# A change to a kernel

A Trainium2 kernel in raw Bass. Each change is traced through the code before it is run; then its result is given, and at the end why.

## The inputs

From the reference program:

~~~python
kernel_name = 'mk_adaln_ffn_d2_seqx_r8_380e8b'
~~~

The reference program's inputs, by name, type and shape:

~~~text
x: float32 [128, 32, 512]
cond_128: float32 [128, 128]
fside_S_0: float32 [32]
L0_cond_W0: float32 [128, 128]
L0_cond_b0: float32 [128]
L0_cond_W1: float32 [128, 128]
L0_cond_b1: float32 [128]
L0_cond_W2: float32 [128, 8]
L0_cond_b2: float32 [8]
L0_cond_weight: float32 [8, 32, 32, 1]
L0_cond_bias_k: float32 [8, 32]
L0_ffn_W_base: float32 [512, 512]
L0_ffn_b_base: float32 [512]
L0_ffn_lora_A: float32 [16, 8, 512]
L0_ffn_lora_B: float32 [16, 512, 8]
L0_ffn_router_W: float32 [16, 512]
L0_ffn_router_b: float32 [16]
L0_ffn_domain_prior: float32 [16]
L0_ffn_active: int32 [4]
L1_cond_weight: float32 [32, 8, 9]
L1_cond_c_weight: float32 [32, 128]
L1_ffn_base_W: float32 [512, 512]
L1_ffn_gate_W: float32 [28, 512]
L1_ffn_lora_A: float32 [28, 8, 512]
L1_ffn_lora_B: float32 [28, 512, 8]
~~~

## The kernel

This version passes the check below. Parts that the changes do not touch are left out, as marked.

~~~python
import numpy as np
import concourse.bass as bass
from concourse import mybir
from contextlib import ExitStack
P = 128
BATCH, CH, D = 128, 32, 512
BT = P // CH
NT = BATCH // BT
HC = D // P
NPH, NQ = 4, D // 4
GROUPS, GC, TAPS = 4, 8, 9
CG = BT * GROUPS
WIN = 12
KIM = WIN * GC
NQP = NQ + 2
E0, ACT0, R = 16, 4, 8
L0N = ACT0 * R
Z0N = L0N + ACT0
E1 = 28
L1N = E1 * R
H1N = L1N + E1
HB = L1N // 2
K1 = HB + 1
K0 = 3 * L0N + 5
MK = 8
SCALING = 2.0
EPS = 1e-12
UNROLL, LAG = 4, 2
C_COND, C_W0, C_W1, C_W2, C_B2, C_B0, C_B1, C_FS, C_CW = 0, 128, 256, 384, 392, 400, 401, 402, 403
C_END = C_CW + CH
class Tile:
# ... lines 32 to 35 left out
    def n(self):
        return self.c if self.i is None else self.i * UNROLL + self.c
    def mod(self, m):
        return self.c % m
    def over(self, m):
        return self.c // m if self.i is None else self.i * (UNROLL // m) + self.c // m
    def live(self):
        return self.i is not None or 0 <= self.c < NT
def steps(engine, step, first, last, loop_from, loops):
    for c in range(first, loop_from):
        step(Tile(None, c))
    with engine.Fori(0, loops) as i:
        for u in range(UNROLL):
            step(Tile(i, loop_from + u))
    for c in range(loop_from + loops * UNROLL, last + 1):
        step(Tile(None, c))
def build(nc, x, pack, kw, experts, router, active, b_base, w0, w1, a1, b1, wc, out):
# ... lines 53 to 57 left out
    with ctx:
        def sb(name, shape, dt=f32):
            return ctx.enter_context(nc.sbuf_tensor(name, shape, dt))
        def pb(name):
            return ctx.enter_context(nc.psum_tensor(name, [P, 512], f32))
        def sem(name):
            return ctx.enter_context(nc.semaphore(name))
        scratch = nc.dram_tensor("x1_scratch", (NT, P, NPH, NQP), f32, kind="Internal").ap()
        pack_sb = sb("pack_sb", [P, C_END])
        kw_sb = sb("kw_sb", [BT * MK, CH + 1, P])
        exp_sb = sb("exp_sb", [P, 2, D])
# ... lines 69 to 90 stand in the diff
        pick_bias = sb("pick_bias", [1, K0])
        pick_rs1 = sb("pick_rs1", [P, K1], f32r)
        minus_lo_row = sb("minus_lo_row", [P, 1])
        iota_slot = sb("iota_slot", [P, ACT0, R], i32)
# ... lines 95 to 98 left out
        sel = sb("sel", [P, K0])
        sel_r = sb("sel_r", [E0, ACT0])
        mask_c = sb("mask_c", [P, BT])
        mask_t = sb("mask_t", [P, NT])
        m1 = sb("m1", [P, BATCH])
        m2 = sb("m2", [P, BATCH])
        am = sb("am", [P, MK])
# ... lines 106 to 110 left out
        att_m = sb("att_m", [P, BT, MK])
        att_t = sb("att_t", [BT * MK, NT])
        beta0 = sb("beta0", [P, NT])
        beta1 = sb("beta1", [P, NT])
        beta5 = sb("beta5", [P, NT, 5])
        rs0 = sb("rs0", [P, Z0N])
        vcol = sb("vcol", [E0, 1])
        vcol2 = sb("vcol2", [E0, 1])
        vmat = sb("vmat", [E0, P])
        vrow = sb("vrow", [P, ACT0])
# ... lines 121 to 130 stand in the diff
        z0_sum = sb("z0_sum", [P, 1])
        z0_rec = sb("z0_rec", [P, 1])
        alpha = sb("alpha", [P, ACT0])
        g0 = sb("g0", [P, L0N])
        g0s = sb("g0s", [P, K0])
# ... lines 136 to 141 stand in the diff
        top = sb("top", [P, 8])
        top_i = sb("top_i", [P, 8], u32)
# ... lines 144 to 151 left out
        gate = sb("gate", [P, E1])
        g1 = sb("g1", [P, 2, K1])
# ... lines 154 to 161 stand in the diff
        x_loaded = [sem(f"x_loaded{n}") for n in range(4)]
        x1_stored = [sem(f"x1_stored{n}") for n in range(4)]
        win_loaded = [sem(f"win_loaded{n}") for n in range(2)]
        y_stored = [sem(f"y_stored{n}") for n in range(2)]
        zeroed_id, ident_done, ones_done, picks_zeroed = sem("zeroed_id"), sem("ident_done"), sem("ones_done"), sem("picks_zeroed")
        picks_done, iotas_done, mix_zeroed, x1_padded = sem("picks_done"), sem("iotas_done"), sem("mix_zeroed"), sem("x1_padded")
        g1_padded, lomask_0, lomask_1, lomask_2, lomask_done = sem("g1_padded"), sem("lomask_0"), sem("lomask_1"), sem("lomask_2"), sem("lomask_done")
        masks_done, u1_mm, m1_done = sem("masks_done"), sem("u1_mm"), sem("m1_done")
        u2_mm, m2_done = sem("u2_mm"), sem("m2_done")
# ... lines 171 to 180 stand in the diff
        rs0_mm, rs0_done, vlog_done, vcol2_done, vmat_done = sem("rs0_mm"), sem("rs0_done"), sem("vlog_done"), sem("vcol2_done"), sem("vmat_done")
        vrow_mm, vrow_done, z_mul_done, z_add_done = sem("vrow_mm"), sem("vrow_done"), sem("z_mul_done"), sem("z_add_done")
# ... lines 183 to 195 stand in the diff
        g1_tr, g1t_hi_done, g1t_lo_done = sem("g1_tr"), sem("g1t_hi_done"), sem("g1t_lo_done")
# ... lines 197 to 203 stand in the diff
            if t.i is None and t.c < 0:
                return
            eng.wait_ge(semaphore, t.n() + 1)
        def after_dma(eng, semaphores, tile, ahead=0, count=16):
            t = tile + ahead
            if t.i is None and t.c < 0:
                return
            m = len(semaphores)
            eng.wait_ge(semaphores[t.mod(m)], (t.over(m) + 1) * count)
        @block.sync
        def _(sp):
            sp.dma_start(pack_sb[:], pack).then_inc(ld_pack, 16)
            sp.dma_start(act_sb[:], active).then_inc(ld_act, 16)
            sp.dma_start(kw_sb[:], kw.rearrange("k (o p) -> k o p", p=P)).then_inc(ld_kw, 16)
# ... lines 218 to 240 stand in the diff
                if (s + -3).live():
                    v = s + -3
                    after(sp, y_done, v)
                    sp.dma_start(out_v[v.n()], y_sb[:, v.mod(2), :]).then_inc(y_stored[v.mod(2)], 16)
                if s.live():
                    after(sp, x1_done, s)
                    sp.dma_start(scratch[s.n()], x1[:, s.mod(4)]).then_inc(x1_stored[s.mod(4)], 16)
# ... lines 248 to 251 left out
        def _(pool):
# ... lines 253 to 259 left out
            pool.memset(minus_lo_row[:], 0.0).then_inc(lomask_0, 1)
            pool.wait_ge(lomask_0, 1)
            pool.memset(minus_lo_row[2 * L0N:3 * L0N], -1.0).then_inc(lomask_1, 1)
            pool.wait_ge(lomask_1, 1)
            pool.affine_select(out=minus_lo_row[:], in_=minus_lo_row[:], compare_op=ALU.not_equal, fill=-1.0,
                               base=-(3 * L0N + 2), pattern=[[0, 1]], channel_multiplier=1).then_inc(lomask_2, 1)
# ... lines 266 to 282 stand in the diff
                    after(pool, g0_tr, s, -1)
                    pool.tensor_copy(g0s[:, 3 * L0N:K0], beta5[:, s.n(), :]).then_inc(g0_beta_done, 1)
                if (s + -LAG).live():
                    v = s + -LAG
                    if v.i is None and v.c == 0:
# ... lines 288 to 294 stand in the diff
            act.wait_ge(u1_mm, 1)
            nc.scalar.activation(m1[:], p_c0[:, 0:P], ACT.Gelu, bias=pack_sb[:, C_B0:C_B0 + 1]).then_inc(m1_done, 1)
            act.wait_ge(u2_mm, 1)
            nc.scalar.activation(m2[:], p_c0[:, 0:P], ACT.Gelu, bias=pack_sb[:, C_B1:C_B1 + 1]).then_inc(m2_done, 1)
            act.wait_ge(eps_done, 1)
# ... lines 300 to 352 stand in the diff
                                         accum_out=t_sum[:]).then_inc(t_exp_done, 1)
            steps(act, step, -1, NT + 2, 3, 7)
        @block.vector
        def _(dve):
# ... lines 357 to 374 left out
            V.tensor_tensor(sel_r[:], iota_row[:], act_sb[0:E0, :], ALU.is_equal).then_inc(sel_r_done, 1)
            dve.wait_ge(act8_done, 1)
            dve.wait_ge(sel_zeroed, 1)
            for n in range(3):
                V.tensor_tensor(sel[:, n * L0N:(n + 1) * L0N].rearrange("p (s r) -> p s r", r=R), iota_slot[:],
                                act8[:].unsqueeze(2).to_broadcast([P, ACT0, R]), ALU.is_equal).then_inc(sel_done, 1)
# ... lines 381 to 391 stand in the diff
            V.tensor_scalar(att[:], am_exp[:], am_rec[:], None, ALU.mult).then_inc(att_done, 1)
            dve.wait_ge(att_done, 1)
            dve.wait_ge(masks_done, 2)
# ... lines 395 to 417 stand in the diff
            dve.wait_ge(beta5_hi, 1)
            V.tensor_tensor(beta5[:, :, 1], beta0[:], beta5[:, :, 0], ALU.subtract).then_inc(beta5_lo, 1)
# ... lines 420 to 422 left out
            dve.wait_ge(vlog_done, 1)
            V.tensor_tensor(vmat[:, 0:1], vcol[:], rt_sb[:, D:D + 1], ALU.add).then_inc(vcol2_done, 1)
# ... lines 425 to 433 stand in the diff
            dve.wait_ge(z_mul_done, 1)
            dve.wait_ge(vrow_done, 1)
            V.tensor_tensor(z_add[:, :, L0N:Z0N], z_add[:, :, L0N:Z0N],
# ... lines 437 to 450 stand in the diff
                    V.reciprocal(z0_rec[:], z0_sum[:]).then_inc(z0_rec_done, 1)
# ... lines 452 to 454 left out
                    V.tensor_tensor(g0[:].rearrange("p (s r) -> p s r", r=R), z0[:, 0:L0N].rearrange("p (s r) -> p s r", r=R),
                                    alpha[:].unsqueeze(2).to_broadcast([P, ACT0, R]), ALU.mult).then_inc(g0_done, 1)
                    after(dve, g0_done, s)
                    after(dve, g0_tr, s, -1)
                    V.tensor_copy(g0s[:, 0:3 * L0N].rearrange("p (a n) -> p a n", n=L0N)[:, 0:3:2, :].bitcast(f32r),
# ... lines 460 to 478 stand in the diff
                    after_dma(dve, y_stored, v, -2)
                    V.tensor_tensor(y_sb[:, v.mod(2), :].rearrange("p (q f) -> p f q", f=NPH),
                                    p_y1[:].rearrange("p (f q) -> p f q", f=NPH), x1[:, v.mod(4), :, 1:1 + NQ],
                                    ALU.add).then_inc(y_done, 1)
# ... lines 483 to 502 stand in the diff
                    if v.i is None and v.c == 0:
                        dve.wait_ge(rs1_done, 1)
                        dve.wait_ge(beta1_done, BT)
# ... lines 506 to 537 left out
            steps(dve, step, -1, NT + 2, 3, 7)
# ... lines 539 to 559 stand in the diff
            pe.wait_ge(ld_rt, 16)
            for c in range(HC):
                mm(p_h1[:, c * Z0N:c * Z0N + L0N], exp_sb[:, 0, c * P:(c + 1) * P], sel[:, 0:L0N], start=True, stop=True)
# ... lines 563 to 681 stand in the diff
def lay_out(i):
    f = np.float32
    pack = np.zeros((P, C_END), f)
# ... lines 685 to 691 left out
    pack[:, C_FS] = np.tile(i["fside_S_0"], BT)
# ... lines 693 to 697 left out
    experts = np.stack([i["L0_ffn_lora_A"].reshape(P, D),
                        by_phase(i["L0_ffn_lora_B"].transpose(0, 2, 1).reshape(P, D))], 1)
    router = np.concatenate([i["L0_ffn_router_W"], i["L0_ffn_router_b"][:, None], i["L0_ffn_domain_prior"][:, None]], 1)
    w0 = by_phase(i["L0_ffn_W_base"].T).reshape(HC, P, D).transpose(1, 0, 2)
# ... lines 702 to 713 stand in the diff
        "router": c(router), "active": c(np.broadcast_to(i["L0_ffn_active"], (P, ACT0))),
        "b_base": c(by_phase(i["L0_ffn_b_base"])[None, :]), "w0": c(w0.reshape(P, -1)), "w1": c(w1), "a1": c(a1),
        "b1": c(b1.reshape(HB, -1)), "wc": c(wc.reshape(KIM, -1)),
# ... lines 717 to 728 left out
~~~

## The check

Each version is built for the chip and then run in the instruction-level simulator with its race detector on. The run must end, and the outputs must be finite and agree with the reference within bounds. A version can fail by a data race, a semaphore race, a deadlock, NaN or inf, wrong values, a read of memory that it has not written, or a refusal by the build. The simulator fills memory that was never written with NaN and refuses most reads of bytes that still belong to an earlier tile.

## Change 1, to the kernel above

~~~diff
--- before.py
+++ after.py
@@ -69,22 +69,22 @@
         rt_sb = sb("rt_sb", [E0, D + 2])
         act_sb = sb("act_sb", [P, ACT0], i32)
         bb_sb = sb("bb_sb", [1, D])
-        w_sb = sb("w_sb", [P, 2, HC, D])
+        w0_sb = sb("w0_sb", [P, HC, D])
+        w1_sb = sb("w1_sb", [P, HC, D])
         a1_sb = sb("a1_sb", [P, HC, H1N])
         b1_sb = sb("b1_sb", [HB, 2, D])
         wc_sb = sb("wc_sb", [KIM, GROUPS, NPH * GC])
-        w_hi = sb("w_hi", [P, 2, HC, D], f32r)
-        w_lo = sb("w_lo", [P, 2, HC, D], f32r)
-        a0_hi = sb("a0_hi", [P, HC, Z0N], f32r)
-        a0_lo = sb("a0_lo", [P, HC, Z0N], f32r)
+        w0_hi = sb("w0_hi", [P, HC, Z0N + D], f32r)
+        w0_lo = sb("w0_lo", [P, HC, Z0N + D], f32r)
+        w1_hi = sb("w1_hi", [P, HC, D], f32r)
+        w1_lo = sb("w1_lo", [P, HC, D], f32r)
         a1_hi = sb("a1_hi", [P, HC, H1N], f32r)
         a1_lo = sb("a1_lo", [P, HC, H1N], f32r)
         b0_round = sb("b0_round", [K0, D], f32r)
         b0_stack = sb("b0_stack", [K0, D], f32r)
         b1_hi = sb("b1_hi", [K1, 2, D], f32r)
         b1_lo = sb("b1_lo", [K1, 2, D], f32r)
-        mix_hi = sb("mix_hi", [P, NT, P], f32r)
-        mix_lo = sb("mix_lo", [P, NT, P], f32r)
+        mix = sb("mix", [P, NT, P])
         ident = sb("ident", [P, P])
         ones_r = sb("ones_r", [P, P], f32r)
         pick_rs0 = sb("pick_rs0", [P, K0], f32r)
@@ -121,10 +121,8 @@
         z_add = sb("z_add", [P, NT, Z0N])
         rs1 = sb("rs1", [P, H1N])
         x_sb = sb("x_sb", [P, 4, D])
-        x_hi = sb("x_hi", [P, 2, D], f32r)
-        x_lo = sb("x_lo", [P, 2, D], f32r)
-        c0_hi = sb("c0_hi", [P, D], f32r)
-        c0_lo = sb("c0_lo", [P, D], f32r)
+        c0_hi = sb("c0_hi", [P, 2, D], f32r)
+        c0_lo = sb("c0_lo", [P, 2, D], f32r)
         z0 = sb("z0", [P, Z0N])
         z0_nmax = sb("z0_nmax", [P, 1])
         z0_exp = sb("z0_exp", [P, ACT0])
@@ -136,6 +134,7 @@
         g0t = sb("g0t", [K0, P], f32r)
         x1 = sb("x1", [P, 4, NPH, NQP])
         win = sb("win", [KIM, 2, CG, NQ])
+        cv = sb("cv", [P, D])
         c1_hi = sb("c1_hi", [P, NPH, P], f32r)
         c1_lo = sb("c1_lo", [P, NPH, P], f32r)
         h1 = sb("h1", [P, H1N])
@@ -154,8 +153,12 @@
         g1t_hi = sb("g1t_hi", [K1, 2, P], f32r)
         g1t_lo = sb("g1t_lo", [K1, 2, P], f32r)
         y_sb = sb("y_sb", [P, 2, D])
-        p_c0, p_y0, p_z0, p_g0 = pb("p_c0"), pb("p_y0"), pb("p_z0"), pb("p_g0")
-        p_c1, p_y1, p_h1, p_g1 = pb("p_c1"), pb("p_y1"), pb("p_h1"), pb("p_g1")
+        p_c0, p_y0a, p_y0b, p_g = pb("p_c0"), pb("p_y0a"), pb("p_y0b"), pb("p_g")
+        p_cv, p_c1, p_h1, p_y1 = pb("p_cv"), pb("p_c1"), pb("p_h1"), pb("p_y1")
+        p_g1t = p_g[0:K1, 0:2 * P].rearrange("p (a n) -> p a n", a=2)
+        p_g0t = p_g[0:K0, 2 * P:3 * P]
+        NY = D // 2
+        p_y0 = (p_y0a[:, Z0N:Z0N + NY], p_y0b[:, 0:NY])
         ld_pack, ld_kw, ld_exp, ld_rt = sem("ld_pack"), sem("ld_kw"), sem("ld_exp"), sem("ld_rt")
         ld_act, ld_bb, ld_w0, ld_w1 = sem("ld_act"), sem("ld_bb"), sem("ld_w0"), sem("ld_w1")
         ld_a1, ld_b1, ld_wc = sem("ld_a1"), sem("ld_b1"), sem("ld_wc")
@@ -171,10 +174,11 @@
         am_mm, am_done, am_max_done, am_exp_done = sem("am_mm"), sem("am_done"), sem("am_max_done"), sem("am_exp_done")
         am_rec_done, att_done, att_m_done, att_t_mm, att_t_done = sem("am_rec_done"), sem("att_done"), sem("att_m_done"), sem("att_t_mm"), sem("att_t_done")
         beta1_mm, beta1_done, beta0_mm, beta0_done = sem("beta1_mm"), sem("beta1_done"), sem("beta0_mm"), sem("beta0_done")
-        mix_mm, mix_hi_done, mix_lo_done = sem("mix_mm"), sem("mix_hi_done"), sem("mix_lo_done")
+        mix_mm, mix_a_done, mix_b_done = sem("mix_mm"), sem("mix_a_done"), sem("mix_b_done")
         iota_e_done, act8_done, sel_zeroed, sel_done, sel_r_done = sem("iota_e_done"), sem("act8_done"), sem("sel_zeroed"), sem("sel_done"), sem("sel_r_done")
         a0_mm, a0_hi_done, a0_lo_done = sem("a0_mm"), sem("a0_hi_done"), sem("a0_lo_done")
-        w_hi_done, w_lo_done = sem("w_hi_done"), sem("w_lo_done")
+        w0_hi_done, w0_lo_done = sem("w0_hi_done"), sem("w0_lo_done")
+        w1_hi_done, w1_lo_done = sem("w1_hi_done"), sem("w1_lo_done")
         a1_hi_done, a1_lo_done = sem("a1_hi_done"), sem("a1_lo_done")
         b0_mm, b0_round_done, b0_done = sem("b0_mm"), sem("b0_round_done"), sem("b0_done")
         b1_mm, b1_hi_done, b1_lo_done = sem("b1_mm"), sem("b1_hi_done"), sem("b1_lo_done")
@@ -183,13 +187,13 @@
         rs1_mm, rs1_done = sem("rs1_mm"), sem("rs1_done")
         beta5_ones, beta5_hi, beta5_lo, beta5_done = sem("beta5_ones"), sem("beta5_hi"), sem("beta5_lo"), sem("beta5_done")
         eps_done = sem("eps_done")
-        x_hi_done, x_lo_done = sem("x_hi_done"), sem("x_lo_done")
+        cv_mm, cv_done = sem("cv_mm"), sem("cv_done")
         c0_mm, c0_hi_done, c0_lo_done = sem("c0_mm"), sem("c0_hi_done"), sem("c0_lo_done")
         z0_mm, z0_done, z0_nmax_done, z0_exp_done = sem("z0_mm"), sem("z0_done"), sem("z0_nmax_done"), sem("z0_exp_done")
         z0_rec_done, alpha_done, g0_done, g0_hi_done = sem("z0_rec_done"), sem("alpha_done"), sem("g0_done"), sem("g0_hi_done")
         g0_lo_done, g0_beta_done = sem("g0_lo_done"), sem("g0_beta_done")
         g0_tr, g0t_done, y0_mm, x1_done = sem("g0_tr"), sem("g0t_done"), sem("y0_mm"), sem("x1_done")
-        c1_mm, c1_hi_done, c1_lo_done = sem("c1_mm"), sem("c1_hi_done"), sem("c1_lo_done")
+        c1_tr, c1_hi_done, c1_lo_done = sem("c1_tr"), sem("c1_hi_done"), sem("c1_lo_done")
         h1_mm, logits_done, h1_done, top_done, top_i_done, ntop_done = sem("h1_mm"), sem("logits_done"), sem("h1_done"), sem("top_done"), sem("top_i_done"), sem("ntop_done")
         top_f_done, t_exp_done, t_rec_done, prob_done = sem("top_f_done"), sem("t_exp_done"), sem("t_rec_done"), sem("prob_done")
         gate_a_done, gate_b_done, gate_done, g1_done, g1_beta_done = sem("gate_a_done"), sem("gate_b_done"), sem("gate_done"), sem("g1_done"), sem("g1_beta_done")
@@ -197,7 +201,7 @@
         y1_mm, y_done = sem("y1_mm"), sem("y_done")
         x_v = x.rearrange("(t b) c h -> t (b c) h", b=BT)
         out_v = out.rearrange("(t b) c h -> t (b c) h", b=BT)
-        scr_w = scratch
+        windows = scratch.rearrange("t (a i) f q -> t (i f) a q", i=GC)
         block = ctx.enter_context(nc.Block())
         def after(eng, semaphore, tile, ahead=0):
             t = tile + ahead
@@ -218,23 +222,21 @@
             sp.dma_start(x_sb[:, 0, :], x_v[0]).then_inc(x_loaded[0], 16)
             sp.dma_start(exp_sb[:], experts.rearrange("p (a d) -> p a d", a=2)).then_inc(ld_exp, 16)
             sp.dma_start(rt_sb[:], router).then_inc(ld_rt, 16)
-            sp.dma_start(w_sb[:, 0], w0.rearrange("p (c d) -> p c d", c=HC)).then_inc(ld_w0, 16)
+            sp.dma_start(w0_sb[:], w0.rearrange("p (c d) -> p c d", c=HC)).then_inc(ld_w0, 16)
             sp.dma_start(bb_sb[:], b_base).then_inc(ld_bb, 16)
             sp.dma_start(x_sb[:, 1, :], x_v[1]).then_inc(x_loaded[1], 16)
             sp.dma_start(a1_sb[:], a1.rearrange("p (c n) -> p c n", c=HC)).then_inc(ld_a1, 16)
-            sp.dma_start(w_sb[:, 1], w1.rearrange("p (c d) -> p c d", c=HC)).then_inc(ld_w1, 16)
+            sp.dma_start(w1_sb[:], w1.rearrange("p (c d) -> p c d", c=HC)).then_inc(ld_w1, 16)
             sp.dma_start(wc_sb[:], wc.rearrange("k (g n) -> k g n", g=GROUPS)).then_inc(ld_wc, 16)
             sp.dma_start(b1_sb[:], b1.rearrange("p (a d) -> p a d", a=2)).then_inc(ld_b1, 16)
             def step(s):
                 if (s + -1).live():
                     v = s + -1
                     after_dma(sp, x1_stored, v)
-                    after(sp, c1_mm, v, -2)
-                    sv = scratch[v.n()].rearrange("(cg i) f q -> i f cg q", i=GC)
-                    for j in range(3):
-                        for f in range(NPH):
-                            r0 = (j * NPH + f) * GC
-                            sp.dma_start(win[r0:r0 + GC, v.mod(2)], sv[:, f, :, j:j + NQ]).then_inc(win_loaded[v.mod(2)], 16)
+                    after(sp, cv_mm, v, -2)
+                    for j in range(WIN // NPH):
+                        rows = slice(j * NPH * GC, (j + 1) * NPH * GC)
+                        sp.dma_start(win[rows, v.mod(2)], windows[v.n()][:, :, j:j + NQ]).then_inc(win_loaded[v.mod(2)], 16)
                 if (s + 2).live() and (s.i is not None or s.c >= 0):
                     after(sp, x1_done, s, -2)
                     sp.dma_start(x_sb[:, (s + 2).mod(4), :], x_v[(s + 2).n()]).then_inc(x_loaded[(s + 2).mod(4)], 16)
@@ -266,17 +268,11 @@
             pool.wait_ge(lomask_2, 1)
             pool.affine_select(out=minus_lo_row[:], in_=minus_lo_row[:], compare_op=ALU.not_equal, fill=-1.0,
                                base=-(3 * L0N + 4), pattern=[[0, 1]], channel_multiplier=1).then_inc(lomask_done, 1)
-            pool.memset(mix_hi[:].bitcast(f32), 0.0).then_inc(mix_zeroed, 1)
-            pool.memset(mix_lo[:].bitcast(f32), 0.0).then_inc(mix_zeroed, 1)
+            pool.memset(mix[:], 0.0).then_inc(mix_zeroed, 1)
             pool.memset(g1[:, 0, HB:K1], 0.0).then_inc(g1_padded, 1)
             for f in range(2):
                 pool.memset(x1[:, :, :, f * (NQP - 1):f * (NQP - 1) + 1], 0.0).then_inc(x1_padded, 1)
             def step(s):
-                if (s + 1).live():
-                    t = s + 1
-                    after(pool, x_hi_done, t)
-                    pool.tensor_tensor(x_lo[:, t.mod(2), :], x_sb[:, t.mod(4), :],
-                                       x_hi[:, t.mod(2), :].bitcast(f32), ALU.subtract).then_inc(x_lo_done, 1)
                 if s.live():
                     if s.i is None and s.c == 0:
                         pool.wait_ge(beta5_done, 1)
@@ -288,7 +284,7 @@
                         pool.wait_ge(beta1_done, BT)
                     after(pool, g1_tr, v, -1)
                     pool.tensor_copy(g1[:, 1, HB:K1], beta1[:, bass.ds(v.n(), 1)]).then_inc(g1_beta_done, 1)
-            steps(pool, step, -1, NT + 1, 3, 7)
+            steps(pool, step, 0, NT + 1, 3, 7)
         @block.scalar
         def _(act):
             act.wait_ge(ld_pack, 16)
@@ -300,53 +296,49 @@
             nc.scalar.activation(vcol[:], vcol2[:], ACT.Ln).then_inc(vlog_done, 1)
             act.wait_ge(am_max_done, 1)
             nc.scalar.activation(am_exp[:], am[:], ACT.Exp, bias=am_max[:], accum_out=am_sum[:]).then_inc(am_exp_done, 1)
-            act.wait_ge(x_loaded[0], 16)
-            nc.scalar.copy(x_hi[:, 0, :], x_sb[:, 0, :]).then_inc(x_hi_done, 1)
             act.wait_ge(ld_w0, 16)
-            nc.scalar.copy(w_hi[:, 0], w_sb[:, 0]).then_inc(w_hi_done, 1)
+            nc.scalar.copy(w0_hi[:, :, Z0N:Z0N + D], w0_sb[:]).then_inc(w0_hi_done, 1)
             act.wait_ge(a0_mm, 1)
-            nc.scalar.copy(a0_hi[:], p_h1[:, 0:HC * Z0N].rearrange("p (c n) -> p c n", c=HC)).then_inc(a0_hi_done, 1)
+            nc.scalar.copy(w0_hi[:, :, 0:Z0N], p_h1[:, 0:HC * Z0N].rearrange("p (c n) -> p c n", c=HC)).then_inc(a0_hi_done, 1)
             act.wait_ge(mix_mm, 1)
-            act.wait_ge(mix_zeroed, 2)
+            act.wait_ge(mix_zeroed, 1)
             for b in range(BT):
-                for h, bank in enumerate((p_c1, p_y1)):
-                    rows = slice(b * CH, (b + 1) * CH)
-                    nc.scalar.copy(mix_hi[rows, :, b * CH + 16 * h:b * CH + 16 * h + 16],
-                                   bank[rows, :].rearrange("p (o t) -> p t o", t=NT)).then_inc(mix_hi_done, 1)
+                rows = slice(b * CH, (b + 1) * CH)
+                nc.scalar.copy(mix[rows, :, b * CH:b * CH + CH // 2],
+                               p_cv[rows, :].rearrange("p (o t) -> p t o", t=NT)).then_inc(mix_a_done, 1)
             act.wait_ge(b0_mm, 1)
-            nc.scalar.copy(b0_round[:], p_y0[0:K0, :]).then_inc(b0_round_done, 1)
+            nc.scalar.copy(b0_round[:], p_y1[0:K0, :]).then_inc(b0_round_done, 1)
             def step(s):
-                if (s + 1).live() and (s.i is not None or s.c >= 0):
-                    t = s + 1
-                    after_dma(act, x_loaded, t)
-                    after(act, c0_mm, t, -2)
-                    nc.scalar.copy(x_hi[:, t.mod(2), :], x_sb[:, t.mod(4), :]).then_inc(x_hi_done, 1)
                 if s.live():
                     after(act, z0_nmax_done, s)
                     nc.scalar.activation(z0_exp[:], z0[:, L0N:Z0N], ACT.Exp, bias=z0_nmax[:],
                                          accum_out=z0_sum[:]).then_inc(z0_exp_done, 1)
+                if (s + -LAG).live():
+                    after(act, cv_mm, s, -LAG)
+                    nc.scalar.copy(cv[:], p_cv[:]).then_inc(cv_done, 1)
+                if (s + 1).live():
+                    t = s + 1
+                    after(act, c0_mm, t)
+                    nc.scalar.copy(c0_hi[:, t.mod(2), :], p_c0[:]).then_inc(c0_hi_done, 1)
+                if s.live():
+                    after(act, g0_tr, s)
+                    nc.scalar.copy(g0t[:], p_g0t).then_inc(g0t_done, 1)
                 if (s + -3).live():
                     after(act, g1_tr, s, -3)
-                    nc.scalar.copy(g1t_hi[:], p_g1[0:K1, 0:2 * P].rearrange("p (a n) -> p a n", a=2)).then_inc(g1t_hi_done, 1)
-                if (s + -LAG).live():
-                    after(act, c1_mm, s, -LAG)
+                    nc.scalar.copy(g1t_hi[:], p_g1t).then_inc(g1t_hi_done, 1)
+                if (s + -LAG).live():
+                    after(act, c1_tr, s, -LAG)
                     nc.scalar.copy(c1_hi[:].rearrange("p r (a o) -> p a r o", o=GC),
                                    p_c1[:].rearrange("p (a r o) -> p a r o", r=NPH, o=GC)).then_inc(c1_hi_done, 1)
-                if s.live():
-                    after(act, g0_tr, s)
-                    nc.scalar.copy(g0t[:], p_g0[0:K0, 0:P]).then_inc(g0t_done, 1)
-                if (s + 1).live():
-                    after(act, c0_mm, s, 1)
-                    nc.scalar.copy(c0_hi[:], p_c0[:]).then_inc(c0_hi_done, 1)
                 if s.i is None and s.c == 0:
                     act.wait_ge(ld_a1, 16)
                     nc.scalar.copy(a1_hi[:], a1_sb[:]).then_inc(a1_hi_done, 1)
                     act.wait_ge(ld_w1, 16)
-                    nc.scalar.copy(w_hi[:, 1], w_sb[:, 1]).then_inc(w_hi_done, 1)
+                    nc.scalar.copy(w1_hi[:], w1_sb[:]).then_inc(w1_hi_done, 1)
                 if s.i is None and s.c == 1:
                     for a in range(2):
                         act.wait_ge(b1_mm, a + 1)
-                        nc.scalar.copy(b1_hi[:, a, :], (p_g1, p_h1)[a][0:K1, :]).then_inc(b1_hi_done, 1)
+                        nc.scalar.copy(b1_hi[:, a, :], (p_cv, p_h1)[a][0:K1, :]).then_inc(b1_hi_done, 1)
                 if (s + -LAG).live():
                     after(act, ntop_done, s, -LAG)
                     nc.scalar.activation(t_exp[:], top[:, 0:2], ACT.Exp, bias=ntop[:],
@@ -381,11 +373,11 @@
             dve.wait_ge(ld_rt, 16)
             V.tensor_scalar(vcol2[:], rt_sb[:, D + 1:D + 2], EPS, None, ALU.add).then_inc(eps_done, 1)
             dve.wait_ge(am_mm, 1)
-            V.tensor_tensor(am[:], p_z0[:, 0:MK], pack_sb[:, C_B2:C_B2 + MK], ALU.add).then_inc(am_done, 1)
+            V.tensor_tensor(am[:], p_g[:, 0:MK], pack_sb[:, C_B2:C_B2 + MK], ALU.add).then_inc(am_done, 1)
             dve.wait_ge(am_done, 1)
             V.tensor_reduce(am_max[:], am[:], X, ALU.max, negate=True).then_inc(am_max_done, 1)
             dve.wait_ge(beta1_mm, 1)
-            V.tensor_scalar(beta1[:], p_g0[:, 0:NT], pack_sb[:, C_FS:C_FS + 1], None, ALU.add).then_inc(beta1_done, BT)
+            V.tensor_scalar(beta1[:], p_c1[:, 0:NT], pack_sb[:, C_FS:C_FS + 1], None, ALU.add).then_inc(beta1_done, BT)
             dve.wait_ge(am_exp_done, 1)
             V.reciprocal(am_rec[:], am_sum[:]).then_inc(am_rec_done, 1)
             dve.wait_ge(am_rec_done, 1)
@@ -395,23 +387,21 @@
             V.tensor_tensor(att_m[:], att[:].unsqueeze(1).to_broadcast([P, BT, MK]),
                             mask_c[:].unsqueeze(2).to_broadcast([P, BT, MK]), ALU.mult).then_inc(att_m_done, 1)
             dve.wait_ge(att_t_mm, 1)
-            V.tensor_copy(att_t[:], p_z0[0:BT * MK, 0:NT]).then_inc(att_t_done, 1)
+            V.tensor_copy(att_t[:], p_g[0:BT * MK, 0:NT]).then_inc(att_t_done, 1)
             dve.wait_ge(a0_hi_done, 1)
-            V.tensor_tensor(a0_lo[:], p_h1[:, 0:HC * Z0N].rearrange("p (c n) -> p c n", c=HC), a0_hi[:].bitcast(f32),
-                            ALU.subtract).then_inc(a0_lo_done, 1)
-            dve.wait_ge(w_hi_done, 1)
-            V.tensor_tensor(w_lo[:, 0], w_sb[:, 0], w_hi[:, 0].bitcast(f32), ALU.subtract).then_inc(w_lo_done, 1)
+            V.tensor_tensor(w0_lo[:, :, 0:Z0N], p_h1[:, 0:HC * Z0N].rearrange("p (c n) -> p c n", c=HC),
+                            w0_hi[:, :, 0:Z0N].bitcast(f32), ALU.subtract).then_inc(a0_lo_done, 1)
+            dve.wait_ge(w0_hi_done, 1)
+            V.tensor_tensor(w0_lo[:, :, Z0N:Z0N + D], w0_sb[:], w0_hi[:, :, Z0N:Z0N + D].bitcast(f32),
+                            ALU.subtract).then_inc(w0_lo_done, 1)
+            dve.wait_ge(mix_mm, 1)
+            dve.wait_ge(mix_zeroed, 1)
+            for b in range(BT):
+                rows = slice(b * CH, (b + 1) * CH)
+                V.tensor_copy(mix[rows, :, b * CH + CH // 2:(b + 1) * CH],
+                              p_y0b[rows, :].rearrange("p (o t) -> p t o", t=NT)).then_inc(mix_b_done, 1)
             dve.wait_ge(beta0_mm, 1)
-            V.tensor_copy(beta0[:], p_g0[:, 0:NT]).then_inc(beta0_done, 1)
-            n = 0
-            for b in range(BT):
-                for h, bank in enumerate((p_c1, p_y1)):
-                    n += 1
-                    dve.wait_ge(mix_hi_done, n)
-                    rows = slice(b * CH, (b + 1) * CH)
-                    cols = slice(b * CH + 16 * h, b * CH + 16 * h + 16)
-                    V.tensor_tensor(mix_lo[rows, :, cols], bank[rows, :].rearrange("p (o t) -> p t o", t=NT),
-                                    mix_hi[rows, :, cols].bitcast(f32), ALU.subtract).then_inc(mix_lo_done, 1)
+            V.tensor_copy(beta0[:], p_c1[:, 0:NT]).then_inc(beta0_done, 1)
             V.memset(beta5[:, :, 3:5], 1.0).then_inc(beta5_ones, 1)
             dve.wait_ge(beta0_done, 1)
             V.tensor_copy(beta5[:, :, 0].bitcast(f32r), beta0[:]).then_inc(beta5_hi, 1)
@@ -425,9 +415,9 @@
             dve.wait_ge(vcol2_done, 1)
             V.tensor_copy(vmat[:, 1:P], vmat[:, 0:1].to_broadcast([E0, P - 1])).then_inc(vmat_done, 1)
             dve.wait_ge(rs0_mm, 1)
-            V.tensor_copy(rs0[:], p_g1[:, 0:Z0N]).then_inc(rs0_done, 1)
+            V.tensor_copy(rs0[:], p_h1[:, 0:Z0N]).then_inc(rs0_done, 1)
             dve.wait_ge(vrow_mm, 1)
-            V.tensor_copy(vrow[:], p_g1[:, 64:64 + ACT0]).then_inc(vrow_done, 1)
+            V.tensor_copy(vrow[:], p_h1[:, 0:ACT0]).then_inc(vrow_done, 1)
             dve.wait_ge(rs0_done, 1)
             V.tensor_tensor(z_add[:], rs0[:].unsqueeze(1).to_broadcast([P, NT, Z0N]),
                             beta0[:].unsqueeze(2).to_broadcast([P, NT, Z0N]), ALU.mult).then_inc(z_mul_done, 1)
@@ -437,14 +427,14 @@
                             vrow[:].unsqueeze(1).to_broadcast([P, NT, ACT0]), ALU.add).then_inc(z_add_done, 1)
             dve.wait_ge(b0_round_done, 1)
             dve.wait_ge(lomask_done, 1)
-            V.scalar_tensor_tensor(b0_stack[:], b0_round[:].bitcast(f32), minus_lo_row[0:K0], p_y0[0:K0, :],
+            V.scalar_tensor_tensor(b0_stack[:], b0_round[:].bitcast(f32), minus_lo_row[0:K0], p_y1[0:K0, :],
                                    ALU.mult, ALU.add).then_inc(b0_done, 1)
             def step(s):
                 if s.live():
                     after(dve, z0_mm, s)
                     if s.i is None and s.c == 0:
                         dve.wait_ge(z_add_done, 1)
-                    V.tensor_tensor(z0[:], p_z0[:, 0:Z0N], z_add[:, s.n(), :], ALU.add).then_inc(z0_done, 1)
+                    V.tensor_tensor(z0[:], p_y0a[:, 0:Z0N], z_add[:, s.n(), :], ALU.add).then_inc(z0_done, 1)
                     after(dve, z0_done, s)
                     V.tensor_reduce(z0_nmax[:], z0[:, L0N:Z0N], X, ALU.max, negate=True).then_inc(z0_nmax_done, 1)
                     after(dve, z0_exp_done, s)
@@ -460,19 +450,20 @@
                                   g0[:].unsqueeze(1).to_broadcast([P, 2, L0N])).then_inc(g0_hi_done, 1)
                     after(dve, g0_hi_done, s)
                     V.tensor_tensor(g0s[:, L0N:2 * L0N], g0[:], g0s[:, 0:L0N], ALU.subtract).then_inc(g0_lo_done, 1)
+                if (s + 1).live():
+                    t = s + 1
+                    after(dve, c0_hi_done, t)
+                    V.tensor_tensor(c0_lo[:, t.mod(2), :], p_c0[:], c0_hi[:, t.mod(2), :].bitcast(f32),
+                                    ALU.subtract).then_inc(c0_lo_done, 1)
                 if (s + -3).live():
                     after(dve, g1t_hi_done, s, -3)
-                    V.tensor_tensor(g1t_lo[:], p_g1[0:K1, 0:2 * P].rearrange("p (a n) -> p a n", a=2),
-                                    g1t_hi[:].bitcast(f32), ALU.subtract).then_inc(g1t_lo_done, 1)
+                    V.tensor_tensor(g1t_lo[:], p_g1t, g1t_hi[:].bitcast(f32), ALU.subtract).then_inc(g1t_lo_done, 1)
                 if (s + -LAG).live():
                     after(dve, c1_hi_done, s, -LAG)
                     V.tensor_tensor(c1_lo[:].rearrange("p r (a o) -> p a r o", o=GC),
                                     p_c1[:].rearrange("p (a r o) -> p a r o", r=NPH, o=GC),
                                     c1_hi[:].bitcast(f32).rearrange("p r (a o) -> p a r o", o=GC),
                                     ALU.subtract).then_inc(c1_lo_done, 1)
-                if (s + 1).live():
-                    after(dve, c0_hi_done, s, 1)
-                    V.tensor_tensor(c0_lo[:], p_c0[:], c0_hi[:].bitcast(f32), ALU.subtract).then_inc(c0_lo_done, 1)
                 if (s + -3).live():
                     v = s + -3
                     after(dve, y1_mm, v)
@@ -483,20 +474,23 @@
                 if s.live():
                     after(dve, y0_mm, s)
                     after_dma(dve, x1_stored, s, -4)
-                    V.tensor_tensor(x1[:, s.mod(4), :, 1:1 + NQ], p_y0[:].rearrange("p (f q) -> p f q", f=NPH),
-                                    x_sb[:, s.mod(4), :].rearrange("p (q f) -> p f q", f=NPH), ALU.add).then_inc(x1_done, 1)
+                    for n in range(2):
+                        phases = slice(n * NPH // 2, (n + 1) * NPH // 2)
+                        last = V.tensor_tensor(x1[:, s.mod(4), phases, 1:1 + NQ], p_y0[n].rearrange("p (f q) -> p f q", q=NQ),
+                                               x_sb[:, s.mod(4), :].rearrange("p (q f) -> p f q", f=NPH)[:, phases, :], ALU.add)
+                    last.then_inc(x1_done, 1)
                 if s.i is None and s.c == 0:
                     dve.wait_ge(a1_hi_done, 1)
                     V.tensor_tensor(a1_lo[:], a1_sb[:], a1_hi[:].bitcast(f32), ALU.subtract).then_inc(a1_lo_done, 1)
-                    dve.wait_ge(w_hi_done, 2)
-                    V.tensor_tensor(w_lo[:, 1], w_sb[:, 1], w_hi[:, 1].bitcast(f32), ALU.subtract).then_inc(w_lo_done, 1)
+                    dve.wait_ge(w1_hi_done, 1)
+                    V.tensor_tensor(w1_lo[:], w1_sb[:], w1_hi[:].bitcast(f32), ALU.subtract).then_inc(w1_lo_done, 1)
                 if s.i is None and s.c == 1:
                     for a in range(2):
                         dve.wait_ge(b1_hi_done, a + 1)
-                        V.tensor_tensor(b1_lo[:, a, :], (p_g1, p_h1)[a][0:K1, :], b1_hi[:, a, :].bitcast(f32),
+                        V.tensor_tensor(b1_lo[:, a, :], (p_cv, p_h1)[a][0:K1, :], b1_hi[:, a, :].bitcast(f32),
                                         ALU.subtract).then_inc(b1_lo_done, 1)
                     dve.wait_ge(rs1_mm, 1)
-                    V.tensor_copy(rs1[:], p_y1[:, 0:H1N]).then_inc(rs1_done, 1)
+                    V.tensor_copy(rs1[:], p_c1[:, 0:H1N]).then_inc(rs1_done, 1)
                 if (s + -LAG).live():
                     v = s + -LAG
                     after(dve, h1_mm, v)
@@ -539,21 +533,25 @@
         @block.tensor
         def _(pe):
             mm = nc.tensor.matmul
-            def split_mm(psum, lhs, rhs, start, stop):
-                mm(psum, lhs[0], rhs[0], start=start, stop=False)
-                mm(psum, lhs[0], rhs[1], start=False, stop=False)
-                return mm(psum, lhs[1], rhs[0], start=False, stop=stop)
+            def hi_passes(psum, operands, start):
+                for n, (lhs_hi, _, rhs_hi, rhs_lo) in enumerate(operands):
+                    mm(psum, lhs_hi, rhs_hi, start=start and n == 0, stop=False)
+                    mm(psum, lhs_hi, rhs_lo, start=False, stop=False)
+            def lo_passes(psum, operands, stop):
+                for n, (_, lhs_lo, rhs_hi, _) in enumerate(operands):
+                    last = mm(psum, lhs_lo, rhs_hi, start=False, stop=stop and n == len(operands) - 1)
+                return last
             pe.wait_ge(ld_pack, 16)
             cond = pack_sb[:, C_COND:C_COND + BATCH]
             mm(p_c0[:, 0:P], pack_sb[:, C_W0:C_W0 + P], cond, start=True, stop=True).then_inc(u1_mm, 1)
             for b in range(BT):
-                last = mm(p_g0[b * CH:(b + 1) * CH, 0:NT], pack_sb[:, C_CW:C_CW + CH],
+                last = mm(p_c1[b * CH:(b + 1) * CH, 0:NT], pack_sb[:, C_CW:C_CW + CH],
                           cond.rearrange("p (t b) -> p b t", b=BT)[:, b, :], start=True, stop=True)
             last.then_inc(beta1_mm, 1)
             pe.wait_ge(m1_done, 1)
             mm(p_c0[:, 0:P], pack_sb[:, C_W1:C_W1 + P], m1[:], start=True, stop=True).then_inc(u2_mm, 1)
             pe.wait_ge(m2_done, 1)
-            mm(p_z0[:, 0:MK], m2[:], pack_sb[:, C_W2:C_W2 + MK], start=True, stop=True).then_inc(am_mm, 1)
+            mm(p_g[:, 0:MK], m2[:], pack_sb[:, C_W2:C_W2 + MK], start=True, stop=True).then_inc(am_mm, 1)
             pe.wait_ge(sel_done, 3)
             pe.wait_ge(sel_r_done, 1)
             pe.wait_ge(ld_exp, 16)
@@ -563,119 +561,127 @@
                 last = mm(p_h1[:, c * Z0N + L0N:(c + 1) * Z0N], rt_sb[:, c * P:(c + 1) * P], sel_r[:], start=True, stop=True)
             last.then_inc(a0_mm, 1)
             pe.wait_ge(att_m_done, 1)
-            mm(p_z0[0:BT * MK, 0:NT], att_m[:].rearrange("p b k -> p (b k)"), mask_t[:], start=True, stop=True).then_inc(att_t_mm, 1)
+            mm(p_g[0:BT * MK, 0:NT], att_m[:].rearrange("p b k -> p (b k)"), mask_t[:], start=True, stop=True).then_inc(att_t_mm, 1)
             pe.wait_ge(att_t_done, 1)
             pe.wait_ge(ld_kw, 16)
             for o in range(CH):
-                bank = (p_c1, p_y1)[o // 16]
+                bank = (p_cv, p_y0b)[o // 16]
                 last = mm(bank[:, (o % 16) * NT:(o % 16 + 1) * NT], kw_sb[:, o, :], att_t[:], start=True, stop=True)
             last.then_inc(mix_mm, 1)
             pe.wait_ge(beta1_done, BT)
-            mm(p_g0[:, 0:NT], kw_sb[:, CH, :], att_t[:], start=True, stop=True).then_inc(beta0_mm, 1)
+            mm(p_c1[:, 0:NT], kw_sb[:, CH, :], att_t[:], start=True, stop=True).then_inc(beta0_mm, 1)
             pe.wait_ge(a0_lo_done, 1)
             pe.wait_ge(ones_done, 1)
             for c in range(HC):
-                for h, half in enumerate((a0_hi, a0_lo)):
-                    last = mm(p_g1[:, 0:Z0N], ones_r[:], half[:, c, :], start=(c + h == 0), stop=(c == HC - 1 and h == 1))
+                for h, half in enumerate((w0_hi, w0_lo)):
+                    last = mm(p_h1[:, 0:Z0N], ones_r[:], half[:, c, 0:Z0N], start=(c + h == 0), stop=(c == HC - 1 and h == 1))
             last.then_inc(rs0_mm, 1)
             pe.wait_ge(rs0_done, 1)
             pe.wait_ge(vmat_done, 1)
-            mm(p_g1[:, 64:64 + ACT0], vmat[:], sel_r[:], start=True, stop=True).then_inc(vrow_mm, 1)
-            pe.wait_ge(w_lo_done, 1)
+            mm(p_h1[:, 0:ACT0], vmat[:], sel_r[:], start=True, stop=True).then_inc(vrow_mm, 1)
+            pe.wait_ge(w0_lo_done, 1)
             pe.wait_ge(picks_done, 3)
             pe.wait_ge(ld_bb, 16)
-            mm(p_y0[0:K0, :], sel[:], exp_sb[:, 1, :], start=True, stop=False)
+            mm(p_y1[0:K0, :], sel[:], exp_sb[:, 1, :], start=True, stop=False)
             for c in range(HC):
-                mm(p_y0[0:K0, :], pick_rs0[:], w_hi[:, 0, c, :], start=False, stop=False)
-                mm(p_y0[0:K0, :], pick_rs0[:], w_lo[:, 0, c, :], start=False, stop=False)
-            mm(p_y0[0:K0, :], pick_bias[:], bb_sb[:], start=False, stop=True).then_inc(b0_mm, 1)
-            pe.wait_ge(mix_lo_done, 2 * BT)
+                mm(p_y1[0:K0, :], pick_rs0[:], w0_hi[:, c, Z0N:Z0N + D], start=False, stop=False)
+                mm(p_y1[0:K0, :], pick_rs0[:], w0_lo[:, c, Z0N:Z0N + D], start=False, stop=False)
+            mm(p_y1[0:K0, :], pick_bias[:], bb_sb[:], start=False, stop=True).then_inc(b0_mm, 1)
+            pe.wait_ge(mix_a_done, BT)
+            pe.wait_ge(mix_b_done, BT)
             def step(s):
+                c0_pairs = [(c0_hi[:, s.mod(2), c * P:(c + 1) * P], c0_lo[:, s.mod(2), c * P:(c + 1) * P]) for c in range(HC)]
                 if s.live():
                     after(pe, c0_lo_done, s)
-                    after(pe, z0_done, s, -1)
+                    after(pe, x1_done, s, -1)
+                    first = [(*c0_pairs[c], w0_hi[:, c, 0:Z0N + NY], w0_lo[:, c, 0:Z0N + NY]) for c in range(HC)]
+                    hi_passes(p_y0a[:, 0:Z0N + NY], first, True)
+                    lo_passes(p_y0a[:, 0:Z0N + NY], first, True).then_inc(z0_mm, 1)
+                if (s + -LAG).live():
+                    v = s + -LAG
+                    after_dma(pe, win_loaded, v, 0, 16 * (WIN // NPH))
+                    after(pe, cv_done, v, -1)
+                    if v.i is None and v.c == 0:
+                        pe.wait_ge(ld_wc, 16)
+                        pe.wait_ge(b1_hi_done, 2)
+                        pe.wait_ge(b1_lo_done, 2)
+                    for g in range(GROUPS):
+                        last = mm(p_cv[g * CH:(g + 1) * CH, :], wc_sb[:, g, :],
+                                  win[:, v.mod(2)].rearrange("p (b g) q -> p g b q", g=GROUPS)[:, g], start=True, stop=True)
+                    last.then_inc(cv_mm, 1)
+                if (s + 1).live():
+                    t = s + 1
+                    after_dma(pe, x_loaded, t)
+                    after(pe, c0_lo_done, s)
                     for c in range(HC):
                         cols = slice(c * P, (c + 1) * P)
-                        last = split_mm(p_z0[:, 0:Z0N], (c0_hi[:, cols], c0_lo[:, cols]), (a0_hi[:, c, :], a0_lo[:, c, :]),
-                                        c == 0, c == HC - 1)
-                    last.then_inc(z0_mm, 1)
-                    if s.i is None and s.c == 0:
-                        pe.wait_ge(b0_done, 1)
-                    after(pe, x1_done, s, -1)
-                    for c in range(HC):
-                        cols = slice(c * P, (c + 1) * P)
-                        split_mm(p_y0[:], (c0_hi[:, cols], c0_lo[:, cols]), (w_hi[:, 0, c, :], w_lo[:, 0, c, :]), c == 0, False)
+                        last = mm(p_c0[:, cols], x_sb[:, t.mod(4), cols], mix[:, t.n(), :], start=True, stop=True)
+                    last.then_inc(c0_mm, 1)
+                if (s + -LAG).live():
+                    v = s + -LAG
+                    after(pe, cv_done, v)
+                    after(pe, c1_lo_done, v, -1)
+                    if v.i is None and v.c == 0:
+                        pe.wait_ge(rs1_done, 1)
+                    for b in range(BT):
+                        cols = slice(b * P, (b + 1) * P)
+                        last = nc.tensor.transpose(p_c1[:, cols], cv[:, cols], ident[:])
+                    last.then_inc(c1_tr, 1)
                 if (s + -3).live():
                     v = s + -3
                     after(pe, g1_done, v)
                     after(pe, g1_beta_done, v)
                     after(pe, g1t_lo_done, v, -1)
+                    after(pe, g0t_done, s, -1)
                     if v.i is None and v.c == 0:
                         pe.wait_ge(g1_padded, 1)
-                        pe.wait_ge(b1_lo_done, 2)
                     for a in range(2):
-                        last = nc.tensor.transpose(p_g1[0:K1, a * P:(a + 1) * P], g1[:, a, :], ident[:])
+                        last = nc.tensor.transpose(p_g1t[:, a, :], g1[:, a, :], ident[:])
                     last.then_inc(g1_tr, 1)
-                if (s + -LAG).live():
-                    v = s + -LAG
-                    after_dma(pe, win_loaded, v, 0, 16 * WIN)
-                    after(pe, c1_lo_done, v, -1)
-                    if v.i is None and v.c == 0:
-                        pe.wait_ge(ld_wc, 16)
-                    for a in range(CG):
-                        last = mm(p_c1[:, a * CH:(a + 1) * CH], win[:, v.mod(2), a, :], wc_sb[:, a % GROUPS, :],
-                                  start=True, stop=True)
-                    last.then_inc(c1_mm, 1)
                 if s.live():
                     after(pe, g0_lo_done, s)
                     after(pe, g0_beta_done, s)
                     after(pe, g0t_done, s, -1)
-                    nc.tensor.transpose(p_g0[0:K0, 0:P], g0s[:], ident[:]).then_inc(g0_tr, 1)
-                if (s + 1).live():
-                    t = s + 1
-                    after(pe, x_lo_done, t)
-                    after(pe, c0_lo_done, s)
-                    for c in range(HC):
-                        cols = slice(c * P, (c + 1) * P)
-                        last = split_mm(p_c0[:, cols], (x_hi[:, t.mod(2), cols], x_lo[:, t.mod(2), cols]),
-                                        (mix_hi[:, t.n(), :], mix_lo[:, t.n(), :]), True, True)
-                    last.then_inc(c0_mm, 1)
+                    nc.tensor.transpose(p_g0t, g0s[:], ident[:]).then_inc(g0_tr, 1)
+                    other = [(*c0_pairs[c], w0_hi[:, c, Z0N + NY:Z0N + D], w0_lo[:, c, Z0N + NY:Z0N + D]) for c in range(HC)]
+                    hi_passes(p_y0[1], other, True)
+                    lo_passes(p_y0[1], other, False)
                 if (s + -3).live():
+                    ranks = [(g1t_hi[:, a, :], g1t_lo[:, a, :], b1_hi[:, a, :], b1_lo[:, a, :]) for a in range(2)]
+                    after(pe, g1t_hi_done, s, -3)
+                    hi_passes(p_y1[:], ranks, False)
                     after(pe, g1t_lo_done, s, -3)
-                    for a in range(2):
-                        last = split_mm(p_y1[:], (g1t_hi[:, a, :], g1t_lo[:, a, :]), (b1_hi[:, a, :], b1_lo[:, a, :]),
-                                        False, a == 1)
-                    last.then_inc(y1_mm, 1)
+                    lo_passes(p_y1[:], ranks, True).then_inc(y1_mm, 1)
                 if s.live():
                     after(pe, g0t_done, s)
-                    mm(p_y0[:], g0t[:], b0_stack[:], start=False, stop=True).then_inc(y0_mm, 1)
+                    mm(p_y0[0], g0t[:], b0_stack[:, 0:NY], start=False, stop=True, skip_group_check=True)
+                    last = mm(p_y0[1], g0t[:], b0_stack[:, NY:D], start=False, stop=True)
+                    last.then_inc(y0_mm, 1)
                 if s.i is None and s.c == 0:
                     pe.wait_ge(ld_b1, 16)
-                    mm(p_g1[0:K1, :], ident[0:HB, 0:K1], b1_sb[:, 0, :], start=True, stop=True).then_inc(b1_mm, 1)
+                    mm(p_cv[0:K1, :], ident[0:HB, 0:K1], b1_sb[:, 0, :], start=True, stop=True).then_inc(b1_mm, 1)
                     mm(p_h1[0:K1, :], ident[0:HB, 0:K1], b1_sb[:, 1, :], start=True, stop=False)
-                    pe.wait_ge(w_lo_done, 2)
+                    pe.wait_ge(w1_lo_done, 1)
                     for c in range(HC):
-                        mm(p_h1[0:K1, :], pick_rs1[:], w_hi[:, 1, c, :], start=False, stop=False)
-                        last = mm(p_h1[0:K1, :], pick_rs1[:], w_lo[:, 1, c, :], start=False, stop=(c == HC - 1))
+                        mm(p_h1[0:K1, :], pick_rs1[:], w1_hi[:, c, :], start=False, stop=False)
+                        last = mm(p_h1[0:K1, :], pick_rs1[:], w1_lo[:, c, :], start=False, stop=(c == HC - 1))
                     last.then_inc(b1_mm, 1)
                     for c in range(HC):
-                        mm(p_y1[:, 0:H1N], ones_r[:], a1_hi[:, c, :], start=(c == 0), stop=False)
-                        last = mm(p_y1[:, 0:H1N], ones_r[:], a1_lo[:, c, :], start=False, stop=(c == HC - 1))
+                        mm(p_c1[:, 0:H1N], ones_r[:], a1_hi[:, c, :], start=(c == 0), stop=False)
+                        last = mm(p_c1[:, 0:H1N], ones_r[:], a1_lo[:, c, :], start=False, stop=(c == HC - 1))
                     last.then_inc(rs1_mm, 1)
                 if (s + -LAG).live():
                     v = s + -LAG
+                    lows = [(c1_hi[:, c, :], c1_lo[:, c, :], a1_hi[:, c, :], a1_lo[:, c, :]) for c in range(HC)]
+                    full = [(c1_hi[:, c, :], c1_lo[:, c, :], w1_hi[:, c, :], w1_lo[:, c, :]) for c in range(HC)]
+                    after(pe, c1_hi_done, v)
+                    after(pe, h1_done, v, -1)
+                    hi_passes(p_h1[:, 0:H1N], lows, True)
                     after(pe, c1_lo_done, v)
-                    after(pe, h1_done, v, -1)
-                    if v.i is None and v.c == 0:
-                        pe.wait_ge(b1_lo_done, 2)
-                        pe.wait_ge(rs1_done, 1)
-                    for c in range(HC):
-                        last = split_mm(p_h1[:, 0:H1N], (c1_hi[:, c, :], c1_lo[:, c, :]), (a1_hi[:, c, :], a1_lo[:, c, :]),
-                                        c == 0, c == HC - 1)
-                    last.then_inc(h1_mm, 1)
+                    lo_passes(p_h1[:, 0:H1N], lows, True).then_inc(h1_mm, 1)
                     after(pe, y_done, v, -1)
-                    for c in range(HC):
-                        split_mm(p_y1[:], (c1_hi[:, c, :], c1_lo[:, c, :]), (w_hi[:, 1, c, :], w_lo[:, 1, c, :]), c == 0, False)
+                    hi_passes(p_y1[:], full, True)
+                    lo_passes(p_y1[:], full, False)
             steps(pe, step, -1, NT + 2, 3, 7)
 def by_phase(a):
     return np.ascontiguousarray(a.reshape(*a.shape[:-1], NQ, NPH).swapaxes(-1, -2)).reshape(a.shape)
@@ -702,12 +708,12 @@
     w1 = by_phase(i["L1_ffn_base_W"].T).reshape(NQ, NPH * D)
     a1 = np.concatenate([i["L1_ffn_lora_A"].reshape(L1N, D), i["L1_ffn_gate_W"]], 0).T.reshape(NQ, NPH * H1N)
     b1 = by_phase(i["L1_ffn_lora_B"].transpose(0, 2, 1).reshape(L1N, D)).reshape(2, HB, D).transpose(1, 0, 2)
-    wc = np.zeros((WIN, GC, GROUPS, NPH, GC), f)
+    wc = np.zeros((WIN // NPH, GC, NPH, GROUPS, NPH, GC), f)
     w = i["L1_cond_weight"].reshape(GROUPS, GC, GC, TAPS)
     for s in range(WIN):
         for r in range(NPH):
             if 0 <= s - r < TAPS:
-                wc[s, :, :, r, :] = w[:, :, :, s - r].transpose(2, 0, 1)
+                wc[s // NPH, :, s % NPH, :, r, :] = w[:, :, :, s - r].transpose(2, 0, 1)
     c = np.ascontiguousarray
     return {
         "x": c(i["x"]), "pack": pack, "kw": c(kw.reshape(BT * MK, -1)), "experts": c(experts.reshape(P, -1)),
~~~

### Trace

1. The diff, hunk by hunk:
- SBUF: `w_sb`, `w_hi`, `w_lo` split into `w0_*` and `w1_*`, with `a0_hi/lo` folded into columns 0:Z0N of `w0_hi/lo`. `mix_hi/lo` become one fp32 `mix`; `x_hi/x_lo` go; `c0_hi/lo` get two slots; `cv` is new.
- PSUM: eight banks renamed `p_c0, p_y0a, p_y0b, p_g, p_cv, p_c1, p_h1, p_y1`. `p_g` holds `p_g1t` (columns 0:256) and `p_g0t` (256:384). `p_y0a` holds z0 and half of y0.
- Semaphores: `mix_a_done`, `mix_b_done`, `w0_*`, `w1_*`, `cv_mm`, `cv_done`, `c1_tr` are new; the `x_hi`/`x_lo` ones go.
- sync: three window DMAs per tile instead of twelve.
- gpsimd: the x_lo work goes; the first step is 0.
- scalar: mix copy, cv copy, reordered step.
- vector: new bank sources, second half of `mix`, c0_lo earlier, x1 in two halves.
- tensor: hi and lo passes, cv matmul, transposes into `p_c1`, new waits in the g1 block.
- Host: `wc` is laid out as (j, i, f, ...).

2. Windows. `t (a i) f q -> t (i f) a q` merges i (stride 4·130) with f (stride 130, count 4), so it is one axis of 32 rows. Row order within j is i·4+f. The host writes `wc[s // NPH, :, s % NPH, ...]` with s = 4j+f, the same order. Three DMAs increment `win_loaded` by 48 per tile; PE waits 16·(WIN // NPH) = 48 per round. The slot is reused only behind `after(sp, cv_mm, v, -2)`. Counts agree.

3. cv and c1. `p_cv` row g·32+r·8+o, column b·128+q. Transposing each 128-column block b gives column b·128+g·32+r·8+o, which is `(a r o)` with a = 4b+g, what the c1 copies read. The output is 128 partitions by 512 fp32, one bank. Layout is right.

4. Setup banks. `p_h1` goes a0, then rs0 behind `a0_lo_done`, then vrow behind `rs0_done`. Is vrow still being read when the b1 group overwrites `p_h1` in step 0? PE has waited `g0t_done` for tile 0 by then, whose chain passes the vector op on z0 that needs `z_add_done`, which needs `vrow_done`. Ordered. `p_cv` and `p_y0b` hold the mix halves; PE waits `mix_a_done` and `mix_b_done` at BT = 4 before its steps. `p_c1` is beta1, beta0, then rs1, and the first transpose waits `rs1_done`.

5. Removed block: `pe.wait_ge(b0_done, 1)`. Who now orders `b0_stack` before its first matmul? That matmul waits `g0t_done` ≥ 1, from `g0_tr`, from `g0_lo_done`, incremented by a vector instruction later in the queue than the `b0_stack` write. The Trainium skill gives VectorE a strict FIFO whose next op starts after the pipe empties, though it warns that this drain does not make a same-engine read safe. Here the later increment comes several semaphore round trips after the write, so the order has support, though it is indirect.

6. `p_y0a`. The z0 and first-half group is 36+256 = 292 columns, closed with stop; then `g0t` is added with `start=False, skip_group_check=True`. Its bits are still set, so it adds; stop has no effect on the bits. Could that write collide with the vector read of z0? It waits `g0t_done(s)`, downstream of `z0_done(s)`. The next z0 write waits `x1_done(s-1)`. `p_y0b` opens its own group with start. Both x1 halves run on VectorE and the second carries the increment.

7. `p_g`, shared by the g1 and g0 transposes. In step s PE writes g1t, then g0t. ScalarE reads g0t first (after `g0_tr`), then g1t, so neither scalar read overlaps the g0 transpose. The vector read of g1t follows `g1t_hi_done`. The next step's g1 transpose waits `g1t_lo_done` for v-1 and the new line `after(pe, g0t_done, s, -1)`. That protects the bank in the steady state.

8. The count of that new wait. It sits under `if (s + -3).live():`, so it runs for s = 3 to NT+2. NT = 128 / (128/32) = 32, so s runs 3 to 34. `steps(pe, step, -1, NT + 2, 3, 7)`: straight steps -1 to 2, loop steps 3 to 30, tail steps 31 to 34.
- s = 3: tile 2, wait ≥ 3. ScalarE has made three increments after step 2. Fine.
- s = 30 (loop): wait ≥ 30. Fine.
- s = 31: ≥ 31. s = 32: t.c = 31, wait ≥ 32. Fine.
- s = 33: s-3 = 30 is live, so the block runs. t.c = 32, and `after` returns early only for `t.i is None and t.c < 0`. It issues `wait_ge(g0t_done, 33)`.

9. Can `g0t_done` reach 33? Its one increment is the scalar copy `nc.scalar.copy(g0t[:], p_g0t).then_inc(g0t_done, 1)` under `if s.live()`, with 0 ≤ c < 32 in straight steps: tiles 0 to 31, total 32. Nothing in setup increments it. `after` has no upper clamp. The lines of Tile's constructor and addition are left out, but `t.n()` returns `c` here and `live` itself relies on c passing NT. The other `g0t_done` waits are under `s.live()`, so they never exceed 32. PE therefore stops at step 33 for ever.

10. What hangs behind it: PE never issues the g1 transpose of tile 30, so `g1_tr` stays at 30; ScalarE and GpSimd wait for `g1_tr` ≥ 31, VectorE for `g1t_hi_done`, and sync for `y_done`. Outputs for tiles 30 and 31 are never stored.

11. Remaining waits in the tail. `after(pe, cv_done, v, -1)` and `c1_lo_done, v, -1` use v ≤ 31. `g1t_lo_done, v, -1`, `h1_done, v, -1` and `y_done, v, -1` use v too. `x1_done, s, -1` is under `s.live()`. Only the one line uses s inside a block governed by s-3.

12. Steady-state order for a cycle: PE z0, cv, c0, c1 transposes, g1, g0, y1 high passes; ScalarE exp, cv, c0_hi, g0t, g1t_hi, c1_hi; VectorE g0, c0_lo, g1t_lo, c1_lo, y, x1. Each wait is met by something earlier. `c0_hi` slot reuse is safe, since `c0_mm(t)` follows PE's reads of tile t-2.

13. Weighing: no race, layout or bank fault appears in the lines traced; the least direct order is `b0_stack` in step 5. The wait for 33 out of 32 increments is certain on every schedule, at PE step 33. The forecast is a hang near the end of the run.

Verdict before the run: it deadlocks (chance of passing: 3 in 100).

### Result

The version deadlocked.

~~~text
DeadlockException: Deadlock detected!
simulate(): machine quiescent with 29 timeline(s) still parked — deadlock:
  core 0 I-1149: parked on SemWait { wait: SyncWait { sync_type: semaphore, id: 231, ant_name: Some("g1t_hi_done"), wait_mode: sem_ge_imm, wait_value: Some(31), wait_reg: None }, receive_overhead_ns: 7 }
  core 0 I-2049: parked on SemWait { wait: SyncWait { sync_type: semaphore, id: 209, ant_name: Some("g0t_done"), wait_mode: sem_ge_imm, wait_value: Some(33), wait_reg: None }, receive_overhead_ns: 29 }
[cut]
~~~

## Trying a fix

Steps 8 and 9 found this: the parked `g0t_done` wait for 33 is PE's at step 33, and `g1t_hi_done` at 31 is VectorE's, as in step 10. The message is cut. The repair must drop only waits for absent tiles 32 and 33; a live guard does so.

~~~diff
--- before.py
+++ after.py
@@ -633,5 +633,6 @@
                     after(pe, g1_beta_done, v)
                     after(pe, g1t_lo_done, v, -1)
-                    after(pe, g0t_done, s, -1)
+                    if (s + -1).live():
+                        after(pe, g0t_done, s, -1)
                     if v.i is None and v.c == 0:
                         pe.wait_ge(g1_padded, 1)
~~~

The guard keeps the wait for s = 3 to 32, loop steps included, and drops it at 33 and 34. The wait at step 32 already covers all 32 scalar reads of `p_g0t`, so `p_g` stays protected. No count or allocation changes. The remaining risk is a race report or wrong value that the hang hid; the printed waits make that unlikely. Chance of passing: 88 in 100.

The patched version passed the check.

The run confirms that the unreachable waits were the whole of the hang, and that no second fault hid behind them in the simulator; the patched version was not run on a chip. The patch cures the fault. It drops two waits with no read of `p_g0t` behind them and gives up no overlap and no part of the change. An upper bound in `after` would serve as well.

## Why change 1 failed

A wait for a count above the total of increments is never met, in whatever order the engines run; the rule comes from the code. Before the change, `g0t_done, s, -1` was waited on only under `if s.live()`, and `p_g0` and `p_g1` were separate banks. A chip would hang too (not run); the Trainium skill on debugging hangs lists unsatisfiable semaphore waits as a cause.

The trace in hindsight. The forecast was right, with the right cause; steps 8 and 9 decided it.

Step 11 is false in "Only the one line uses s inside a block governed by s-3": PE's `after(pe, g1t_hi_done, s, -3)` and `after(pe, g1t_lo_done, s, -3)` also pass s, but resolve to tile s-3, at most 31, so they are harmless.

Step 9 leaned on Tile's left-out addition; the message settles that nothing clamps it. Step 5's removed `b0_done` wait: the patched version does not restore it and passed the simulator.

To carry over. When a wait for one tile index is added inside a block guarded by another, lagging index, run the pipeline's tail steps and compare the largest threshold with the total number of increments, checking whether the wait helper skips tiles past the end as well as before the start.
